# Query and key projection split into fp32r high and low parts for images 2 to 7, with the image-1 projection moved into the prologue and the last image's denominator and output steps reordered

A Trainium2 kernel in raw Bass, reviewed for correctness before it was run.

## The reference

~~~python
import numpy as np
import jax
import jax.numpy as jnp
def _softmax(x, axis=-1):
    return jax.nn.softmax(x, axis=axis)
def _gelu(x):
    return jax.nn.gelu(x, approximate=True)
def _silu(x):
    return jax.nn.silu(x)
def _sigmoid(x):
    return jax.nn.sigmoid(x)
def _layernorm(x, axis=-1, eps=1e-05):
    m = jnp.mean(x, axis=axis, keepdims=True)
    v = jnp.var(x, axis=axis, keepdims=True)
    return (x - m) / jnp.sqrt(v + eps)
def _scatter_add(tgt, idx, src, axis=0):
    return tgt.at[idx].add(src)
def _segment_sum(src, seg, n):
    return jax.ops.segment_sum(src, seg, n)
kernel_name = 'mk_conv_seq_d1_conv_nhwc128_r2_e515cf'
def setup_inputs(seed: int=0):
    np.random.seed(seed)
    _w = jnp.asarray
    def _rec_inputs():
        import jax
        import jax.numpy as jnp
        _gk = jax.random.key(seed)
        x = -0.0002928 + 1 * jax.random.normal(jax.random.fold_in(_gk, 1), (8, 32, 32, 64), jnp.float32)
        return x
    x = _rec_inputs()
    def _L0_conv_setup():
        import jax, jax.numpy as jnp
        import numpy as np
        GROUPS = 8
        EPS = 1e-05
        def group_norm(x, gamma, beta):
            B, H, W, C = x.shape
            g = GROUPS
            xg = x.reshape(B, H, W, g, C // g)
            mean = jnp.mean(xg, axis=(1, 2, 4), keepdims=True)
            var = jnp.var(xg, axis=(1, 2, 4), keepdims=True)
            xg = (xg - mean) / jnp.sqrt(var + EPS)
            return gamma * xg.reshape(B, H, W, C) + beta
        key = jax.random.key(seed)
        ks = jax.random.split(key, 6)
        B, H, W, C = (8, 32, 32, 64)
        s = 1.0 / np.sqrt(C)
        return {'x': jax.random.normal(ks[0], (B, H, W, C), jnp.float32), 'gamma': jnp.ones((C,), jnp.float32), 'beta': jnp.zeros((C,), jnp.float32), 'wq': jax.random.normal(ks[1], (C, C), jnp.float32) * s, 'bq': jnp.zeros((C,), jnp.float32), 'wk': jax.random.normal(ks[2], (C, C), jnp.float32) * s, 'bk': jnp.zeros((C,), jnp.float32), 'wv': jax.random.normal(ks[3], (C, C), jnp.float32) * s, 'bv': jnp.zeros((C,), jnp.float32), 'wp': jax.random.normal(ks[4], (C, C), jnp.float32) * s, 'bp': jnp.zeros((C,), jnp.float32)}
    _L0_conv_all = _L0_conv_setup()
    _L0_conv_in = {k: v for k, v in _L0_conv_all.items() if k in ('gamma', 'beta', 'wq', 'bq', 'wk', 'bk', 'wv', 'bv', 'wp', 'bp')}
    del _L0_conv_all
    return {'x': x, 'L0_conv_gamma': _L0_conv_in['gamma'], 'L0_conv_beta': _L0_conv_in['beta'], 'L0_conv_wq': _L0_conv_in['wq'], 'L0_conv_bq': _L0_conv_in['bq'], 'L0_conv_wk': _L0_conv_in['wk'], 'L0_conv_bk': _L0_conv_in['bk'], 'L0_conv_wv': _L0_conv_in['wv'], 'L0_conv_bv': _L0_conv_in['bv'], 'L0_conv_wp': _L0_conv_in['wp'], 'L0_conv_bp': _L0_conv_in['bp']}
def reference(x, L0_conv_gamma, L0_conv_beta, L0_conv_wq, L0_conv_bq, L0_conv_wk, L0_conv_bk, L0_conv_wv, L0_conv_bv, L0_conv_wp, L0_conv_bp):
    import jax
    import jax.numpy as jnp
    def _L0_conv_ref(x, gamma, beta, wq, bq, wk, bk, wv, bv, wp, bp):
        import jax, jax.numpy as jnp
        import numpy as np
        GROUPS = 8
        EPS = 1e-05
        def group_norm(x, gamma, beta):
            B, H, W, C = x.shape
            g = GROUPS
            xg = x.reshape(B, H, W, g, C // g)
            mean = jnp.mean(xg, axis=(1, 2, 4), keepdims=True)
            var = jnp.var(xg, axis=(1, 2, 4), keepdims=True)
            xg = (xg - mean) / jnp.sqrt(var + EPS)
            return gamma * xg.reshape(B, H, W, C) + beta
        B, H, W, C = x.shape
        scale = jnp.asarray(C, jnp.float32) ** (-0.5)
        xn = group_norm(x, gamma, beta)
        N = H * W
        xf = xn.reshape(B, N, C)
        q = xf @ wq + bq
        k = xf @ wk + bk
        v = xf @ wv + bv
        attn = jnp.einsum('bnc,bmc->bnm', q, k) * scale
        attn = jax.nn.softmax(attn, axis=-1)
        out = jnp.einsum('bnm,bmc->bnc', attn, v)
        out = out @ wp + bp
        return (xf + out).reshape(B, H, W, C)
    def _gn(v, G=32, eps=1e-05):
        B_, H_, W_, C_ = v.shape
        g = v.reshape(B_, H_, W_, G, C_ // G)
        m = jnp.mean(g, axis=(1, 2, 4), keepdims=True)
        s = jnp.var(g, axis=(1, 2, 4), keepdims=True)
        return ((g - m) / jnp.sqrt(s + eps)).reshape(v.shape)
    def _ln_c(v, eps=1e-06):
        m = jnp.mean(v, axis=-1, keepdims=True)
        s = jnp.var(v, axis=-1, keepdims=True)
        return (v - m) / jnp.sqrt(s + eps)
    def _ln_t(v, eps=1e-05):
        m = jnp.mean(v, axis=-1, keepdims=True)
        s = jnp.var(v, axis=-1, keepdims=True)
        return (v - m) / jnp.sqrt(s + eps)
    def _to_tokens(v):
        B_, H_, W_, C_ = v.shape
        return v.reshape(B_, H_ * W_, C_)
    def _from_tokens(t, like):
        return t.reshape(like.shape)
    x = _L0_conv_ref(x, L0_conv_gamma, L0_conv_beta, L0_conv_wq, L0_conv_bq, L0_conv_wk, L0_conv_bk, L0_conv_wv, L0_conv_bv, L0_conv_wp, L0_conv_bp)
    return x
_drawn_inputs = setup_inputs
def setup_inputs(seed=0):
    import zlib
    import numpy as np
    out = dict(_drawn_inputs(seed))
    spreads = {'L0_conv_gamma': (1.0, 0.2),
     'L0_conv_beta': (0.0, 0.1),
     'L0_conv_bq': (0.0, 0.562),
     'L0_conv_bk': (0.0, 0.8),
     'L0_conv_bv': (0.0, 0.1),
     'L0_conv_bp': (0.0, 0.1)}
    factors = {}
    for name, (base, spread) in spreads.items():
        noise = np.random.default_rng([zlib.crc32(name.encode()), seed]).standard_normal(out[name].shape)
        drawn = base * np.exp(spread * noise) if base else spread * noise
        out[name] = jnp.asarray(drawn.astype(out[name].dtype))
    for name, factor in factors.items():
        out[name] = (out[name] * factor).astype(out[name].dtype)
    return out
~~~

## The kernel before

This version passed the check below.

~~~python
import numpy as np
import concourse.bass as bass
from concourse import mybir
from contextlib import ExitStack
def attention_block(nc, x, bp, beta, packed_in, out):
    fp32 = mybir.dt.float32
    fp32r = mybir.dt.float32r
    ALU = mybir.AluOpType
    ACT = mybir.ActivationFunctionType
    AX = mybir.AxisListType
    BATCH, HEIGHT, WIDTH, C = x.shape
    PIXELS = HEIGHT * WIDTH
    P = 128
    T = PIXELS // P
    HALF = PIXELS // 2
    PAIRS = T // 2
    GROUPS = 4
    ROWS = P // GROUPS
    SCALE = float(C) ** -0.5
    EPS = 1e-5
    E_RING = 4
    RSTD_AT = 3
    WARM = (6, 2, 1, 7, 10, 2)
    DMA = 16
    MAX_MOVES = 4
    SCORE_MOVES = 2
    x_nat = x.rearrange("b h w c -> b (h w) c").rearrange("b (p t) c -> b p (t c)", p=P)
    out_nat = out.rearrange("b h w c -> b (h w) c").rearrange("b (p t) c -> b p (t c)", p=P)
    def in_all_partitions(v):
        return v.rearrange("(o c) -> o c", o=1).to_broadcast([P, C])
    ctx = ExitStack()
    with ctx:
        def sb(name, shape, dt=fp32):
            return ctx.enter_context(nc.sbuf_tensor(name, shape, dt))
        def ps(name, shape):
            return ctx.enter_context(nc.psum_tensor(name, shape, fp32))
        def sem(name):
            return ctx.enter_context(nc.semaphore(name))
        packed = sb("packed", [P, packed_in.shape[1]])
        identity = packed[:, 0:P]
        group_mean = packed[:, P:2 * P]
        w_qk = packed[:, 2 * P:3 * P]
        w_v_turned = packed[0:C, 3 * P:3 * P + C]
        w_p = packed[0:C, 3 * P + C:4 * P]
        gamma_col = packed[:, 4 * P:4 * P + 1]
        beta_col = packed[0:C, 4 * P + 1:4 * P + 2]
        bias_qk_in = packed[:, 4 * P + 2:4 * P + 3]
        bv_col = packed[0:C, 4 * P + 3:4 * P + 4]
        w_vp = sb("w_vp", [P, P])
        ones = sb("ones", [P, P])
        table_use = sb("table_use", [P, 1])
        beta_wide = sb("beta_wide", [C, P])
        bv_wide = sb("bv_wide", [C, P])
        bias_qk = sb("bias_qk", [P, 1])
        bp_all = sb("bp_all", [P, C])
        beta_all = sb("beta_all", [P, C])
        beta_bp = sb("beta_bp", [P, C])
        bias_out = sb("bias_out", [P, C])
        x_in = [sb(f"x_in{u}", [P, T * C]) for u in range(2)]
        x_T = sb("x_T", [P, HALF])
        xn_T = sb("xn_T", [P, HALF])
        bn6 = sb("bn6", [P, 6])
        part_means = bn6[:, 1:6:3]
        part_moments = bn6[:, 2:6:3]
        group_mean_of = sb("group_mean_of", [P, 1])
        mean_diff = sb("mean_diff", [P, 2])
        var_terms = sb("var_terms", [P, 4])
        var_eps = sb("var_eps", [P, 1])
        minus_half = sb("minus_half", [P, 1])
        rstd = sb("rstd", [P, 1])
        gain = sb("gain", [P, 1])
        diag = sb("diag", [C, 2, C])
        residual = sb("residual", [P, BATCH * T * C])
        centred = sb("centred", [P, T * C])
        scaled = sb("scaled", [P, T * C])
        hi = sb("hi", [P, PIXELS], fp32r)
        lo = sb("lo", [P, PIXELS], fp32r)
        queries_hi = [sb(f"queries_hi{u}", [P, PIXELS], fp32r) for u in range(2)]
        queries_lo = [sb(f"queries_lo{u}", [C + 1, PIXELS], fp32r) for u in range(2)]
        keys_hilo = [sb(f"keys_hilo{u}", [P, PIXELS], fp32r) for u in range(2)]
        keys_guard = [sb(f"keys_guard{u}", [C + 1, PIXELS], fp32r) for u in range(2)]
        values = [sb(f"values{u}", [P, T * C]) for u in range(2)]
        chunk_max = sb("chunk_max", [P, T])
        max_T = sb("max_T", [T, P], fp32r)
        probs = [sb(f"probs{k}", [P, PIXELS]) for k in range(E_RING)]
        prob_sum = [sb(f"prob_sum{u}", [P, PIXELS]) for u in range(2)]
        attn_T = sb("attn_T", [P, HALF])
        den_rows = sb("den_rows", [P, PIXELS // GROUPS])
        inv_den = sb("inv_den", [P, T])
        y_mul = sb("y_mul", [P, T * C])
        y_out = [sb(f"y_out{u}", [P, T * C]) for u in range(2)]
        scores = ps("scores", [P, PIXELS])
        wide = [ps(f"wide{k}", [P, PIXELS]) for k in range(2)]
        attn = ps("attn", [P, HALF])
        misc = ps("misc", [P, HALF])
        packed_loaded = sem("packed_loaded")
        rows_loaded = sem("rows_loaded")
        x_loaded = [sem(f"x_loaded{u}") for u in range(2)]
        max_stacks_moved = sem("max_stacks_moved")
        score_stacks_moved = sem("score_stacks_moved")
        max_placed = sem("max_placed")
        y_freed = [sem(f"y_freed{u}") for u in range(2)]
        ones_done = sem("ones_done")
        guard_done = sem("guard_done")
        half_done = sem("half_done")
        zeros_done = sem("zeros_done")
        wide_done = sem("wide_done")
        w_vp_made = sem("w_vp_made")
        blocks_done = sem("blocks_done")
        biases_made = sem("biases_made")
        biases_done = sem("biases_done")
        bias_out_done = sem("bias_out_done")
        queries_stacked = sem("queries_stacked")
        keys_stacked = sem("keys_stacked")
        max_row_made = sem("max_row_made")
        max_row_done = sem("max_row_done")
        xT_made = sem("xT_made")
        xT_copied = sem("xT_copied")
        bn_done = sem("bn_done")
        moments_done = sem("moments_done")
        mean_made = sem("mean_made")
        mean_done = sem("mean_done")
        diff_done = sem("diff_done")
        diff2_done = sem("diff2_done")
        var_made = sem("var_made")
        var_done = sem("var_done")
        rstd_done = sem("rstd_done")
        gain_done = sem("gain_done")
        xnT_done = sem("xnT_done")
        diag_done = sem("diag_done")
        coef_made = sem("coef_made")
        centred_done = sem("centred_done")
        scaled_done = sem("scaled_done")
        residual_done = sem("residual_done")
        qk_made = sem("qk_made")
        hi_done = sem("hi_done")
        lo_done = sem("lo_done")
        v_made = sem("v_made")
        values_done = sem("values_done")
        wide_made = sem("wide_made")
        max_done = sem("max_done")
        maxT_made = sem("maxT_made")
        maxT_done = sem("maxT_done")
        scores_made = sem("scores_made")
        exp_done = sem("exp_done")
        pv_done = sem("pv_done")
        sum_done = sem("sum_done")
        last_sum_done = sem("last_sum_done")
        attnT_done = sem("attnT_done")
        y_made = sem("y_made")
        sum_freed = sem("sum_freed")
        den_copied = sem("den_copied")
        den_turned = sem("den_turned")
        inv_done = sem("inv_done")
        y_mul_done = sem("y_mul_done")
        y_done = sem("y_done")
        def per_channel(ap):
            return ap.unsqueeze(1).to_broadcast([P, T, C])
        def pixels(ap):
            return ap.rearrange("p (t c) -> p t c", t=T)
        FIRST, LOOP_FROM, LOOP_TO = 0, 1, BATCH - 3
        def all_images(eng, prologue, image):
            prologue()
            image(FIRST, FIRST % 2, prior=False, nxt=True, after=True)
            with eng.Fori(LOOP_FROM, LOOP_TO, 2) as b:
                image(b, LOOP_FROM % 2, prior=True, nxt=True, after=True)
                image(b + 1, (LOOP_FROM + 1) % 2, prior=True, nxt=True, after=True)
            image(BATCH - 3, (BATCH - 3) % 2, prior=True, nxt=True, after=True)
            image(BATCH - 2, (BATCH - 2) % 2, prior=True, nxt=True, after=False)
            image(BATCH - 1, (BATCH - 1) % 2, prior=True, nxt=False, after=False)
        block = ctx.enter_context(nc.Block())
        @block.sync
        def _(sp):
            def load_x(b, u):
                sp.dma_start(x_in[u][:, :], x_nat[bass.ds(b, 1)].rearrange("o p f -> (o p) f")).then_inc(x_loaded[u], DMA)
            def move(to, of, moved):
                sp.dma_start(to.bitcast(fp32), of.bitcast(fp32)).then_inc(moved, DMA)
            def stack_for_scores(p, u):
                sp.wait_ge(lo_done, 2 * p + 2)
                move(keys_guard[u][0:C, :], hi[C:P, :], score_stacks_moved)
                move(queries_lo[u][0:C, :], lo[0:C, :], score_stacks_moved)
            def stack(p, u):
                sp.wait_ge(hi_done, 2 * p + 2)
                move(queries_hi[u][0:C, :], hi[0:C, :], max_stacks_moved)
                move(queries_hi[u][C:P, :], hi[0:C, :], max_stacks_moved)
                move(keys_hilo[u][0:C, :], hi[C:P, :], max_stacks_moved)
                sp.wait_ge(lo_done, 2 * p + 2)
                move(keys_hilo[u][C:P, :], lo[C:P, :], max_stacks_moved)
                stack_for_scores(p, u)
            def place_max(p, u):
                sp.wait_ge(maxT_done, p)
                sp.dma_start(queries_lo[u][C:C + 1, :].bitcast(fp32).rearrange("o (t q) -> o t q", t=T),
                             max_T[:, :].bitcast(fp32)).then_inc(max_placed, DMA)
            def store(b, u):
                sp.wait_ge(y_done, b + 1)
                sp.dma_start(out_nat[bass.ds(b, 1)].rearrange("o p f -> (o p) f"), y_out[u][:, :]).then_inc(y_freed[u], DMA)
            def prologue():
                load_x(0, 0)
                sp.dma_start(packed[:, :], packed_in).then_inc(packed_loaded, DMA)
                load_x(1, 1)
                sp.dma_start(bp_all[:, :], in_all_partitions(bp)).then_inc(rows_loaded, DMA)
                sp.dma_start(beta_all[:, :], in_all_partitions(beta)).then_inc(rows_loaded, DMA)
                stack_for_scores(0, 0)
            def image(b, u, prior, nxt, after):
                if after:
                    sp.wait_ge(centred_done, b + 1)
                    load_x(b + 2, u)
                if nxt:
                    stack(b + 1, 1 - u)
                    place_max(b + 1, 1 - u)
                if prior:
                    store(b - 1, 1 - u)
            all_images(sp, prologue, image)
            store(BATCH - 1, (BATCH - 1) % 2)
            for u in range(2):
                sp.wait_ge(y_freed[u], DMA * (BATCH // 2 + 1))
        @block.gpsimd
        def _(pool):
            def rstd_of(s):
                pool.wait_ge(var_done, s + 1)
                if not isinstance(s, int) or s > 0:
                    pool.wait_ge(gain_done, s)
                nc.gpsimd.tensor_tensor(rstd[:, :], var_eps[:, :], minus_half[:, :], ALU.pow).then_inc(rstd_done, 1)
            def prologue():
                nc.gpsimd.memset(minus_half[:, :], -0.5).then_inc(half_done, 1)
                pool.wait_ge(half_done, 1)
                for u in range(2):
                    nc.gpsimd.memset(keys_guard[u][C:C + 1, :].bitcast(fp32), -1.0).then_inc(guard_done, 1)
                    pool.wait_ge(guard_done, u + 1)
                rstd_of(0)
                rstd_of(1)
            def image(b, u, prior, nxt, after):
                if not nxt:
                    return
                for i in range(1, T):
                    pool.wait_ge(exp_done, 2 * T * b + 2 * i + 2)
                    if i == 1:
                        pool.wait_ge(sum_freed, b + 1)
                        first = probs[0]
                    else:
                        pool.wait_ge(sum_done, (T - 1) * b + i - 1)
                        first = prob_sum[u]
                    nc.gpsimd.tensor_tensor(prob_sum[u][:, :], first[:, :], probs[i % E_RING][:, :],
                                            ALU.add).then_inc(sum_done, 1)
                    if i == RSTD_AT and after:
                        rstd_of(b + 2)
            all_images(pool, prologue, image)
        @block.scalar
        def _(act):
            def copy_xT(s):
                act.wait_ge(xT_made, s + 1)
                act.wait_ge(xnT_done, s)
                nc.scalar.copy(x_T[:, :], misc[:, :]).then_inc(xT_copied, 1)
            def copy_values(p, u, made_in):
                act.wait_ge(v_made, p + 1)
                if not isinstance(p, int) or p >= 2:
                    act.wait_ge(pv_done, T * (p - 1))
                nc.scalar.copy(values[u][:, :], made_in[:, :]).then_inc(values_done, 1)
            def split_hi(p):
                for h in range(2):
                    act.wait_ge(qk_made, 2 * p + h + 1)
                    if h == 0 and (not isinstance(p, int) or p > 0):
                        if not isinstance(p, int) or p > 1:
                            act.wait_ge(max_stacks_moved, MAX_MOVES * DMA * (p - 1))
                        act.wait_ge(score_stacks_moved, SCORE_MOVES * DMA * p)
                    nc.scalar.activation(hi[:, h * HALF:(h + 1) * HALF], wide[0][:, h * HALF:(h + 1) * HALF],
                                         ACT.Identity, bias=bias_qk[:, 0:1]).then_inc(hi_done, 1)
            def copy_attn(b):
                act.wait_ge(pv_done, T * b + T)
                if not isinstance(b, int) or b > 0:
                    act.wait_ge(y_made, b)
                nc.scalar.copy(attn_T[:, :], attn[:, :]).then_inc(attnT_done, 1)
            def prologue():
                act.wait_ge(ones_done, 1)
                nc.scalar.activation(table_use[:, :], ones[:, 0:1], ACT.Exp)
                act.wait_ge(biases_done, 2)
                split_hi(0)
                act.wait_ge(hi_done, 2)
                for half in (slice(0, C), slice(C, P)):
                    nc.scalar.copy(queries_hi[0][half, :], hi[0:C, :]).then_inc(queries_stacked, 1)
                copy_values(0, 0, attn)
                copy_values(1, 1, attn)
                for h in range(2):
                    half = slice(h * HALF, (h + 1) * HALF)
                    act.wait_ge(max_row_made, h + 1)
                    nc.scalar.copy(queries_lo[0][C:C + 1, half], scores[C:C + 1, half]).then_inc(max_row_done, 1)
            def image(b, u, prior, nxt, after):
                if nxt:
                    split_hi(b + 1)
                for i in range(T):
                    for h in range(2):
                        act.wait_ge(scores_made, 2 * T * b + 2 * i + h + 1)
                        if i >= E_RING:
                            act.wait_ge(pv_done, T * b + i - E_RING + 1)
                            summed = max(i - E_RING, 1)
                            if nxt:
                                act.wait_ge(sum_done, (T - 1) * b + summed)
                            else:
                                act.wait_ge(last_sum_done, summed)
                        elif prior:
                            act.wait_ge(pv_done, T * b + i - E_RING + 1)
                            act.wait_ge(sum_done, (T - 1) * b + i - E_RING + 1)
                        nc.scalar.activation(probs[i % E_RING][:, h * HALF:(h + 1) * HALF],
                                             scores[:, h * HALF:(h + 1) * HALF], ACT.Exp,
                                             scale=SCALE).then_inc(exp_done, 1)
                    if i == 0 and prior:
                        copy_attn(b - 1)
                        if nxt:
                            copy_values(b + 1, 1 - u, misc)
                    if i == (1 if prior else 2) and after:
                        copy_xT(b + 2)
            all_images(act, prologue, image)
            copy_attn(BATCH - 1)
        @block.vector
        def _(dve):
            def has_prior(b):
                return not isinstance(b, int) or b > 0
            def part_statistics(s, turned=None):
                if turned is None:
                    dve.wait_ge(xT_copied, s - 1)
                    turned = x_T[:, :]
                else:
                    dve.wait_ge(xT_made, s + 1)
                if has_prior(s):
                    dve.wait_ge(var_made, s)
                nc.vector.bn_stats(bn6[:, :], turned).then_inc(bn_done, 1)
                dve.wait_ge(bn_done, s + 1)
                nc.vector.tensor_scalar(var_terms[:, 2:4], part_moments, 2.0 / HALF, EPS, ALU.mult,
                                        ALU.add).then_inc(moments_done, 1)
            def mean_differences(s):
                dve.wait_ge(mean_made, s + 1)
                nc.vector.reduce_sum(group_mean_of[:, :], misc[:, 0:2], AX.X).then_inc(mean_done, 1)
                dve.wait_ge(mean_done, s + 1)
                nc.vector.tensor_scalar(mean_diff[:, :], part_means, group_mean_of[:, 0:1], None,
                                        ALU.subtract).then_inc(diff_done, 1)
                dve.wait_ge(diff_done, s + 1)
                nc.vector.tensor_tensor(var_terms[:, 0:2], mean_diff[:, :], mean_diff[:, :],
                                        ALU.mult).then_inc(diff2_done, 1)
            def variance(s):
                dve.wait_ge(var_made, s + 1)
                nc.vector.reduce_sum(var_eps[:, :], misc[:, 0:4], AX.X).then_inc(var_done, 1)
            def normalise(s, turned=None):
                dve.wait_ge(rstd_done, s + 1)
                nc.vector.tensor_tensor(gain[:, :], rstd[:, :], gamma_col[:, :], ALU.mult).then_inc(gain_done, 1)
                dve.wait_ge(gain_done, s + 1)
                if has_prior(s):
                    dve.wait_ge(v_made, s)
                nc.vector.tensor_scalar(xn_T[:, :], x_T[:, :] if turned is None else turned, group_mean_of[:, 0:1],
                                        gain[:, 0:1], ALU.subtract, ALU.mult).then_inc(xnT_done, 1)
                if has_prior(s):
                    dve.wait_ge(coef_made, s)
                nc.vector.tensor_scalar(diag[:, 0, :], identity[0:C, 0:C], gain[0:C, 0:1], None, ALU.mult)
                nc.vector.tensor_scalar(diag[:, 1, :], identity[0:C, 0:C], group_mean_of[0:C, 0:1], None,
                                        ALU.mult).then_inc(diag_done, 1)
            def residual_of(s, u, at=0):
                dve.wait_ge(coef_made, s + 1)
                nc.vector.tensor_tensor(pixels(centred[:, :]), pixels(x_in[u][:, :]),
                                        per_channel(misc[:, at + C:at + 2 * C]), ALU.subtract).then_inc(centred_done, 1)
                dve.wait_ge(centred_done, s + 1)
                nc.vector.tensor_tensor(pixels(scaled[:, :]), pixels(centred[:, :]), per_channel(misc[:, at:at + C]),
                                        ALU.mult).then_inc(scaled_done, 1)
                dve.wait_ge(scaled_done, s + 1)
                nc.vector.tensor_tensor(pixels(residual[:, bass.ds(s * (T * C), T * C)]), pixels(scaled[:, :]),
                                        per_channel(bias_out[:, :]), ALU.add).then_inc(residual_done, 1)
            def split_lo_half(p, h):
                half = slice(h * HALF, (h + 1) * HALF)
                dve.wait_ge(hi_done, 2 * p + h + 1)
                if h == 0 and has_prior(p):
                    if not isinstance(p, int) or p > 1:
                        dve.wait_ge(max_stacks_moved, MAX_MOVES * DMA * (p - 1))
                    dve.wait_ge(score_stacks_moved, SCORE_MOVES * DMA * p)
                nc.vector.scalar_tensor_tensor(lo[:, half], wide[0][:, half], bias_qk[:, 0:1],
                                               hi[:, half].bitcast(fp32), ALU.add,
                                               ALU.subtract).then_inc(lo_done, 1)
            def reduce_chunk(p, j):
                dve.wait_ge(wide_made, T * p + j + 1)
                if j == 0 and isinstance(p, int) and p == 1:
                    dve.wait_ge(max_row_made, 2)
                elif j == 0 and has_prior(p):
                    dve.wait_ge(maxT_made, p - 1)
                nc.vector.reduce_max(chunk_max[:, j:j + 1], wide[j % 2][:, :], AX.X).then_inc(max_done, 1)
            def copy_maxT(p):
                dve.wait_ge(maxT_made, p)
                if not isinstance(p, int) or p > 1:
                    dve.wait_ge(max_placed, DMA * (p - 1))
                nc.vector.tensor_copy(max_T[:, :], misc[0:T, 0:P]).then_inc(maxT_done, 1)
            def copy_den(b):
                dve.wait_ge(sum_freed, b + 3)
                nc.vector.tensor_copy(den_rows[:, :], misc[:, 0:PIXELS // GROUPS]).then_inc(den_copied, 1)
            def invert(b):
                dve.wait_ge(den_turned, b + 1)
                turned = misc[:, 0:2 * P:ROWS].rearrange("p (k a c) -> p k a c", k=2, a=2)
                nc.vector.reciprocal(inv_den[:, :].rearrange("p (c k a) -> p k a c", c=2, k=2), turned).then_inc(inv_done, 1)
            def finish(b, u):
                dve.wait_ge(inv_done, b + 1)
                dve.wait_ge(y_made, b + 1)
                nc.vector.tensor_tensor(pixels(y_mul[:, :]), pixels(wide[1][:, 0:HALF]),
                                        inv_den[:, :].unsqueeze(2).to_broadcast([P, T, C]),
                                        ALU.mult).then_inc(y_mul_done, 1)
                dve.wait_ge(y_mul_done, b + 2)
                dve.wait_ge(y_freed[u], (b - u) * (DMA // 2) + DMA)
                nc.vector.tensor_tensor(y_out[u][:, :], y_mul[:, :], residual[:, bass.ds(b * (T * C), T * C)],
                                        ALU.add).then_inc(y_done, 1)
            def sum_probs(b, u, i):
                dve.wait_ge(exp_done, 2 * T * b + 2 * i + 2)
                if i == 1:
                    dve.wait_ge(sum_freed, b + 1)
                    first = probs[0]
                else:
                    dve.wait_ge(last_sum_done, i - 1)
                    first = prob_sum[u]
                nc.vector.tensor_tensor(prob_sum[u][:, :], first[:, :], probs[i % E_RING][:, :],
                                        ALU.add).then_inc(last_sum_done, 1)
            def prologue():
                nc.vector.memset(ones[:, :], 1.0).then_inc(ones_done, 1)
                nc.vector.memset(w_vp[:, :], 0.0).then_inc(zeros_done, 1)
                nc.vector.memset(mean_diff[:, :], 0.0).then_inc(sum_freed, 2)
                nc.vector.memset(y_mul[:, 0:1], 0.0).then_inc(y_mul_done, 1)
                for u in range(2):
                    nc.vector.memset(y_out[u][:, 0:1], 0.0).then_inc(y_freed[u], DMA)
                dve.wait_ge(packed_loaded, DMA)
                nc.vector.tensor_copy(beta_wide[:, :], beta_col.to_broadcast([C, P])).then_inc(wide_done, 1)
                nc.vector.tensor_copy(bv_wide[:, :], bv_col.to_broadcast([C, P])).then_inc(wide_done, 1)
                part_statistics(0, wide[1][:, 0:HALF])
                dve.wait_ge(w_vp_made, 1)
                dve.wait_ge(zeros_done, 1)
                for rows in (slice(0, C), slice(C, P)):
                    nc.vector.tensor_copy(w_vp[rows, rows], attn[rows, 0:C]).then_inc(blocks_done, 1)
                mean_differences(0)
                variance(0)
                dve.wait_ge(biases_made, 1)
                nc.vector.tensor_tensor(bias_qk[:, :], attn[:, 2 * C:2 * C + 1], bias_qk_in, ALU.add).then_inc(biases_done, 1)
                dve.wait_ge(rows_loaded, 2 * DMA)
                nc.vector.tensor_tensor(beta_bp[:, :], beta_all[:, :], bp_all[:, :], ALU.add).then_inc(biases_done, 1)
                normalise(0, wide[1][:, 0:HALF])
                dve.wait_ge(biases_done, 2)
                nc.vector.tensor_tensor(bias_out[:, :], attn[:, C:2 * C], beta_bp[:, :], ALU.add).then_inc(bias_out_done, 1)
                part_statistics(1, scores[:, 0:HALF])
                mean_differences(1)
                split_lo_half(0, 0)
                variance(1)
                split_lo_half(0, 1)
                dve.wait_ge(lo_done, 2)
                nc.vector.tensor_copy(keys_hilo[0][C:P, :], lo[C:P, :]).then_inc(keys_stacked, 1)
                nc.vector.tensor_copy(keys_hilo[0][0:C, :], hi[C:P, :]).then_inc(keys_stacked, 1)
                normalise(1, scores[:, 0:HALF])
                for j in range(T):
                    reduce_chunk(0, j)
            def image(b, u, prior, nxt, after):
                p, s, v = b + 1, b + 2, 1 - u
                if not nxt:
                    for i in range(1, T):
                        sum_probs(b, u, i)
                        if i == 1:
                            copy_den(b - 1)
                        if i == 2:
                            invert(b - 1)
                        if i == 4:
                            finish(b - 1, v)
                    return
                for h in range(2):
                    split_lo_half(p, h)
                if not prior:
                    dve.wait_ge(bias_out_done, 1)
                    residual_of(b, u)
                    residual_of(p, v, 2 * C)
                if after:
                    part_statistics(s)
                reduce_chunk(p, 0)
                if after:
                    mean_differences(s)
                reduce_chunk(p, 1)
                reduce_chunk(p, 2)
                if after:
                    variance(s)
                reduce_chunk(p, 3)
                if after:
                    normalise(s)
                reduce_chunk(p, 4)
                if prior:
                    copy_den(b - 1)
                reduce_chunk(p, 5)
                reduce_chunk(p, 6)
                if prior:
                    invert(b - 1)
                reduce_chunk(p, 7)
                copy_maxT(p)
                if prior:
                    finish(b - 1, v)
                if after:
                    residual_of(s, u)
            all_images(dve, prologue, image)
            copy_den(BATCH - 1)
            invert(BATCH - 1)
            finish(BATCH - 1, (BATCH - 1) % 2)
        @block.tensor
        def _(pe):
            def has_prior(b):
                return not isinstance(b, int) or b > 0
            def transpose_x(s, u, loads, to=misc):
                pe.wait_ge(x_loaded[u], loads)
                for tt in range(PAIRS):
                    last = nc.tensor.transpose(to[:, tt * P:(tt + 1) * P], x_in[u][:, tt * P:(tt + 1) * P],
                                               identity)
                last.then_inc(xT_made, 1)
            def group_means(s):
                pe.wait_ge(bn_done, s + 1)
                nc.tensor.matmul(misc[:, 0:2], group_mean, part_means, start=True,
                                 stop=True).then_inc(mean_made, 1)
            def group_variances(s):
                pe.wait_ge(moments_done, s + 1)
                pe.wait_ge(diff2_done, s + 1)
                nc.tensor.matmul(misc[:, 0:4], group_mean, var_terms[:, :], start=True,
                                 stop=True).then_inc(var_made, 1)
            def coefficients(s, at=0):
                pe.wait_ge(diag_done, s + 1)
                nc.tensor.matmul(misc[:, at:at + 2 * C], ones[0:C, :], diag[:, :, :].rearrange("p a c -> p (a c)"),
                                 start=True, stop=True).then_inc(coef_made, 1)
            def project_qk_half(p, tp):
                pe.wait_ge(xnT_done, p + 1)
                nc.tensor.matmul(wide[0][:, tp * HALF:(tp + 1) * HALF], w_qk[tp * C:(tp + 1) * C, :],
                                 xn_T[tp * C:(tp + 1) * C, :], start=True, stop=True).then_inc(qk_made, 1)
            def project_v(p, to=misc):
                for tt in range(PAIRS):
                    last = nc.tensor.matmul(to[:, tt * P:(tt + 1) * P], xn_T[:, tt * P:(tt + 1) * P], w_vp[:, :],
                                            start=True, stop=True)
                last.then_inc(v_made, 1)
            def max_chunk(p, u, j):
                if j == 0:
                    if isinstance(p, int) and p == 0:
                        pe.wait_ge(queries_stacked, 2)
                        pe.wait_ge(keys_stacked, 2)
                    else:
                        pe.wait_ge(max_stacks_moved, MAX_MOVES * DMA * p)
                    pe.wait_ge(lo_done, 2 * p + 2)
                elif j == 1:
                    if isinstance(p, int) and p == 0:
                        pe.wait_ge(xnT_done, 1)
                    elif not isinstance(p, int) or p > 1:
                        pe.wait_ge(y_mul_done, p - 1)
                else:
                    pe.wait_ge(max_done, T * p + j - 1)
                for h in range(2):
                    last = nc.tensor.matmul(wide[j % 2][:, h * HALF:(h + 1) * HALF],
                                            queries_hi[u][:, j * P:(j + 1) * P],
                                            keys_hilo[u][:, h * HALF:(h + 1) * HALF], start=True, stop=True)
                last.then_inc(wide_made, 1)
            def transpose_max(p):
                pe.wait_ge(max_done, T * p + T)
                nc.tensor.matmul(misc[0:T, 0:P], chunk_max[:, :], identity, start=True,
                                 stop=True).then_inc(maxT_made, 1)
            def turn_first_max(j):
                pe.wait_ge(max_done, j + 1)
                last = nc.tensor.matmul(scores[C:C + 1, j * P:(j + 1) * P], chunk_max[:, j:j + 1], identity,
                                        start=True, stop=True)
                if j % PAIRS == PAIRS - 1:
                    last.then_inc(max_row_made, 1)
            def score_tile(b, u, i):
                first_image = isinstance(b, int) and b == 0
                if i == 0:
                    pe.wait_ge(score_stacks_moved, SCORE_MOVES * DMA * (b + 1))
                    if not first_image:
                        pe.wait_ge(max_placed, DMA * b)
                for h in range(2):
                    half = slice(h * HALF, (h + 1) * HALF)
                    if i > 0:
                        pe.wait_ge(exp_done, 2 * T * b + 2 * i - 1 + h)
                    elif first_image:
                        pe.wait_ge(max_row_done, h + 1)
                    else:
                        pe.wait_ge(exp_done, 2 * T * b - 1 + h)
                    nc.tensor.matmul(scores[:, half], keys_hilo[u][:, i * P:(i + 1) * P], queries_hi[u][:, half],
                                     start=True, stop=False)
                    nc.tensor.matmul(scores[:, half], keys_guard[u][:, i * P:(i + 1) * P], queries_lo[u][:, half],
                                     start=False, stop=True).then_inc(scores_made, 1)
            def weigh_values(b, u, i):
                tp, tt = divmod(i, PAIRS)
                v = values[u][:, (2 * tt + tp) * C:(2 * tt + tp + 1) * C]
                pe.wait_ge(exp_done, 2 * T * b + 2 * i + 2)
                if i == 0:
                    pe.wait_ge(values_done, b + 1)
                    if has_prior(b):
                        pe.wait_ge(attnT_done, b)
                nc.tensor.matmul(attn[0:C, :], v, probs[i % E_RING][:, 0:HALF], start=(i == 0), stop=(i == T - 1),
                                 skip_group_check=True)
                nc.tensor.matmul(attn[C:P, :], v, probs[i % E_RING][:, HALF:PIXELS], start=(i == 0),
                                 stop=(i == T - 1), skip_group_check=True).then_inc(pv_done, 1)
            def turn_outcome(b):
                pe.wait_ge(attnT_done, b + 1)
                for tt in range(PAIRS):
                    last = nc.tensor.transpose(wide[1][:, tt * P:(tt + 1) * P], attn_T[:, tt * P:(tt + 1) * P], identity)
                last.then_inc(y_made, 1)
            def denominators(b, u, last_image=False):
                if last_image:
                    pe.wait_ge(last_sum_done, T - 1)
                else:
                    pe.wait_ge(sum_done, (T - 1) * (b + 1))
                n = PIXELS // GROUPS
                for g in range(GROUPS):
                    last = nc.tensor.matmul(misc[g * ROWS:(g + 1) * ROWS, 0:n], ones[:, 0:ROWS],
                                            prob_sum[u][:, g * n:(g + 1) * n], start=True, stop=True)
                last.then_inc(sum_freed, 1)
            def turn_denominators(b):
                pe.wait_ge(den_copied, b + 1)
                for k in range(2):
                    last = nc.tensor.transpose(misc[:, k * P:(k + 1) * P], den_rows[:, k * P:(k + 1) * P], identity)
                last.then_inc(den_turned, 1)
            def keep_warm(to, products):
                for _ in range(products):
                    nc.tensor.matmul(to[:, 0:P], ones[:, :], ones[:, :], start=True, stop=True)
            def prologue():
                pe.wait_ge(ones_done, 1)
                keep_warm(misc, WARM[0])
                pe.wait_ge(packed_loaded, DMA)
                transpose_x(0, 0, DMA, wide[1])
                for rows in (slice(0, C), slice(C, P)):
                    last = nc.tensor.matmul(attn[rows, 0:C], w_v_turned, w_p, start=True, stop=True)
                last.then_inc(w_vp_made, 1)
                keep_warm(misc, WARM[1])
                group_means(0)
                transpose_x(1, 1, DMA, scores)
                keep_warm(scores[:, HALF:], WARM[2])
                group_variances(0)
                pe.wait_ge(blocks_done, 2)
                pe.wait_ge(wide_done, 2)
                nc.tensor.matmul(attn[:, 2 * C:2 * C + 1], w_qk[0:C, :], beta_col, start=True, stop=True)
                nc.tensor.matmul(attn[:, C:2 * C], beta_wide[:, :], w_vp[0:C, 0:C], start=True, stop=False)
                nc.tensor.matmul(attn[:, C:2 * C], bv_wide[:, :], w_p, start=False, stop=True).then_inc(biases_made, 1)
                keep_warm(scores[:, HALF:], WARM[3])
                project_qk_half(0, 0)
                group_means(1)
                project_qk_half(0, 1)
                group_variances(1)
                pe.wait_ge(bias_out_done, 1)
                project_v(0, attn)
                pe.wait_ge(var_done, 2)
                coefficients(0)
                keep_warm(scores[:, HALF:], WARM[4])
                max_chunk(0, 0, 0)
                max_chunk(0, 0, 1)
                coefficients(1, 2 * C)
                pe.wait_ge(values_done, 1)
                for j in range(2, T):
                    keep_warm(attn, WARM[5])
                    turn_first_max(j - 2)
                    max_chunk(0, 0, j)
                project_v(1, attn)
                turn_first_max(T - 2)
                turn_first_max(T - 1)
            def last_image(b, u):
                v = 1 - u
                weigh_values(b - 1, v, T - 1)
                score_tile(b, u, 0)
                for i in range(1, T):
                    score_tile(b, u, i)
                    weigh_values(b, u, i - 1)
                    if i == 1:
                        pe.wait_ge(maxT_done, b)
                        denominators(b - 1, v)
                    if i == 3:
                        turn_denominators(b - 1)
                    if i == 4:
                        pe.wait_ge(y_mul_done, b)
                        turn_outcome(b - 1)
                weigh_values(b, u, T - 1)
                pe.wait_ge(inv_done, b)
                denominators(b, u, last_image=True)
                turn_denominators(b)
                pe.wait_ge(y_mul_done, b + 1)
                turn_outcome(b)
            def image(b, u, prior, nxt, after):
                if not nxt:
                    return last_image(b, u)
                p, s, v = b + 1, b + 2, 1 - u
                for tp in range(2):
                    project_qk_half(p, tp)
                score_tile(b, u, 0)
                if prior:
                    weigh_values(b - 1, v, T - 1)
                    pe.wait_ge(scaled_done, p + 1)
                    project_v(p)
                score_tile(b, u, 1)
                if after and prior:
                    pe.wait_ge(values_done, p + 1)
                    transpose_x(s, u, (b - u) * (DMA // 2) + 2 * DMA)
                score_tile(b, u, 2)
                weigh_values(b, u, 0)
                weigh_values(b, u, 1)
                if not prior:
                    pe.wait_ge(scaled_done, 2)
                    transpose_x(s, u, 2 * DMA)
                max_chunk(p, v, 0)
                if prior and after:
                    group_means(s)
                score_tile(b, u, 3)
                if not prior:
                    group_means(s)
                max_chunk(p, v, 1)
                score_tile(b, u, 4)
                max_chunk(p, v, 2)
                if after:
                    group_variances(s)
                weigh_values(b, u, 2)
                max_chunk(p, v, 3)
                weigh_values(b, u, 3)
                score_tile(b, u, 5)
                max_chunk(p, v, 4)
                if prior:
                    if after:
                        pe.wait_ge(var_done, s + 1)
                    else:
                        pe.wait_ge(values_done, p + 1)
                    denominators(b - 1, v)
                max_chunk(p, v, 5)
                score_tile(b, u, 6)
                max_chunk(p, v, 6)
                weigh_values(b, u, 4)
                if prior:
                    turn_denominators(b - 1)
                max_chunk(p, v, 7)
                score_tile(b, u, 7)
                weigh_values(b, u, 5)
                if prior:
                    pe.wait_ge(inv_done, b)
                else:
                    pe.wait_ge(var_done, s + 1)
                transpose_max(p)
                weigh_values(b, u, 6)
                if prior:
                    turn_outcome(b - 1)
                if after:
                    pe.wait_ge(maxT_done, p)
                    coefficients(s)
            all_images(pe, prologue, image)
def kernel(**inputs):
    import numpy as _np
    import concourse.bacc as _bacc
    from concourse import mybir as _mybir
    from concourse.bass_utils import run_bass_kernel_spmd as _run
    nc = _bacc.Bacc("TRN2", target_bir_lowering=False, num_devices=1)
    of = {name.removeprefix("L0_conv_"): _np.ascontiguousarray(a) for name, a in inputs.items()}
    channels = of["x"].shape[-1]
    width = channels // 8
    group = (_np.arange(2 * channels) % channels) // width
    identity = _np.eye(2 * channels, dtype=_np.float32)
    group_mean = (group[:, None] == group[None, :]).astype(_np.float32) / _np.float32(4 * width)
    weights = _np.concatenate([of["wq"], of["wk"], of["wv"].T, of["wp"]], axis=1)
    gamma2, beta2, bv2 = (_np.concatenate([of[name], of[name]])[:, None] for name in ("gamma", "beta", "bv"))
    bias_qk = _np.concatenate([of["bq"], of["bk"]])[:, None]
    of["packed"] = _np.concatenate([identity, group_mean, _np.concatenate([weights, weights]), gamma2, beta2,
                                    bias_qk, bv2], axis=1)
    arrays, args = {}, []
    for name in ("x", "bp", "beta", "packed"):
        arrays[f"in_{name}_dram"] = of[name]
        args.append(nc.dram_tensor(f"in_{name}_dram", of[name].shape, _mybir.dt.from_np(of[name].dtype),
                                   kind="ExternalInput").ap())
    shape = of["x"].shape
    out = nc.dram_tensor("out_0_dram", shape, _mybir.dt.float32, kind="ExternalOutput").ap()
    attention_block(nc, *args, out)
    r = _run(nc, [arrays], core_ids=[0])
    return r.results[0]["out_0_dram"]
~~~

## The change

The change replaces the fp32 query/key projection of images 2 to 7 with three fp32r products: high by high, low weights by high input, and high weights by low input, accumulated in PSUM. The weights are split once in the prologue. ScalarE rounds each normalised image into `xn_hi`, and VectorE forms the remainder in `xn_lo`. Image 1 keeps the fp32 product, but its projection now runs at the end of the prologue. In the last image, the previous image's denominators and output turn run earlier, and at the end the outcome is turned before the denominators so that PE does not idle.

~~~diff
--- before.py
+++ after.py
@@ -19,9 +19,10 @@
     SCALE = float(C) ** -0.5
     EPS = 1e-5
     E_RING = 4
     RSTD_AT = 3
-    WARM = (6, 2, 1, 7, 10, 2)
+    XN_HI_AT = 5
+    WARM = (6, 2, 1, 3, 8, 2)
     DMA = 16
     MAX_MOVES = 4
     SCORE_MOVES = 2
     x_nat = x.rearrange("b h w c -> b (h w) c").rearrange("b (p t) c -> b p (t c)", p=P)
@@ -46,8 +47,10 @@
         beta_col = packed[0:C, 4 * P + 1:4 * P + 2]
         bias_qk_in = packed[:, 4 * P + 2:4 * P + 3]
         bv_col = packed[0:C, 4 * P + 3:4 * P + 4]
         w_vp = sb("w_vp", [P, P])
+        w_qk_hi = sb("w_qk_hi", [P, P], fp32r)
+        w_qk_lo = sb("w_qk_lo", [P, P], fp32r)
         ones = sb("ones", [P, P])
         table_use = sb("table_use", [P, 1])
         beta_wide = sb("beta_wide", [C, P])
         bv_wide = sb("bv_wide", [C, P])
@@ -58,8 +61,10 @@
         bias_out = sb("bias_out", [P, C])
         x_in = [sb(f"x_in{u}", [P, T * C]) for u in range(2)]
         x_T = sb("x_T", [P, HALF])
         xn_T = sb("xn_T", [P, HALF])
+        xn_hi = sb("xn_hi", [P, HALF], fp32r)
+        xn_lo = sb("xn_lo", [P, HALF], fp32r)
         bn6 = sb("bn6", [P, 6])
         part_means = bn6[:, 1:6:3]
         part_moments = bn6[:, 2:6:3]
         group_mean_of = sb("group_mean_of", [P, 1])
@@ -106,8 +111,10 @@
         zeros_done = sem("zeros_done")
         wide_done = sem("wide_done")
         w_vp_made = sem("w_vp_made")
         blocks_done = sem("blocks_done")
+        w_qk_hi_done = sem("w_qk_hi_done")
+        w_qk_lo_done = sem("w_qk_lo_done")
         biases_made = sem("biases_made")
         biases_done = sem("biases_done")
         bias_out_done = sem("bias_out_done")
         queries_stacked = sem("queries_stacked")
@@ -126,8 +133,10 @@
         var_done = sem("var_done")
         rstd_done = sem("rstd_done")
         gain_done = sem("gain_done")
         xnT_done = sem("xnT_done")
+        xn_hi_done = sem("xn_hi_done")
+        xn_lo_done = sem("xn_lo_done")
         diag_done = sem("diag_done")
         coef_made = sem("coef_made")
         centred_done = sem("centred_done")
         scaled_done = sem("scaled_done")
@@ -250,8 +259,12 @@
             def copy_xT(s):
                 act.wait_ge(xT_made, s + 1)
                 act.wait_ge(xnT_done, s)
                 nc.scalar.copy(x_T[:, :], misc[:, :]).then_inc(xT_copied, 1)
+            def round_xn(s):
+                act.wait_ge(xnT_done, s + 1)
+                act.wait_ge(qk_made, 2 * s)
+                nc.scalar.copy(xn_hi[:, :], xn_T[:, :]).then_inc(xn_hi_done, 1)
             def copy_values(p, u, made_in):
                 act.wait_ge(v_made, p + 1)
                 if not isinstance(p, int) or p >= 2:
                     act.wait_ge(pv_done, T * (p - 1))
@@ -308,8 +321,10 @@
                         if nxt:
                             copy_values(b + 1, 1 - u, misc)
                     if i == (1 if prior else 2) and after:
                         copy_xT(b + 2)
+                    if i == XN_HI_AT and after:
+                        round_xn(b + 2)
             all_images(act, prologue, image)
             copy_attn(BATCH - 1)
         @block.vector
         def _(dve):
@@ -351,8 +366,12 @@
                     dve.wait_ge(coef_made, s)
                 nc.vector.tensor_scalar(diag[:, 0, :], identity[0:C, 0:C], gain[0:C, 0:1], None, ALU.mult)
                 nc.vector.tensor_scalar(diag[:, 1, :], identity[0:C, 0:C], group_mean_of[0:C, 0:1], None,
                                         ALU.mult).then_inc(diag_done, 1)
+            def split_xn(s):
+                dve.wait_ge(xn_hi_done, s - 1)
+                nc.vector.tensor_tensor(xn_lo[:, :], xn_T[:, :], xn_hi[:, :].bitcast(fp32),
+                                        ALU.subtract).then_inc(xn_lo_done, 1)
             def residual_of(s, u, at=0):
                 dve.wait_ge(coef_made, s + 1)
                 nc.vector.tensor_tensor(pixels(centred[:, :]), pixels(x_in[u][:, :]),
                                         per_channel(misc[:, at + C:at + 2 * C]), ALU.subtract).then_inc(centred_done, 1)
@@ -420,8 +439,9 @@
                     nc.vector.memset(y_out[u][:, 0:1], 0.0).then_inc(y_freed[u], DMA)
                 dve.wait_ge(packed_loaded, DMA)
                 nc.vector.tensor_copy(beta_wide[:, :], beta_col.to_broadcast([C, P])).then_inc(wide_done, 1)
                 nc.vector.tensor_copy(bv_wide[:, :], bv_col.to_broadcast([C, P])).then_inc(wide_done, 1)
+                nc.vector.tensor_copy(w_qk_hi[:, :], w_qk).then_inc(w_qk_hi_done, 1)
                 part_statistics(0, wide[1][:, 0:HALF])
                 dve.wait_ge(w_vp_made, 1)
                 dve.wait_ge(zeros_done, 1)
                 for rows in (slice(0, C), slice(C, P)):
@@ -434,8 +454,11 @@
                 nc.vector.tensor_tensor(beta_bp[:, :], beta_all[:, :], bp_all[:, :], ALU.add).then_inc(biases_done, 1)
                 normalise(0, wide[1][:, 0:HALF])
                 dve.wait_ge(biases_done, 2)
                 nc.vector.tensor_tensor(bias_out[:, :], attn[:, C:2 * C], beta_bp[:, :], ALU.add).then_inc(bias_out_done, 1)
+                dve.wait_ge(w_qk_hi_done, 1)
+                nc.vector.tensor_tensor(w_qk_lo[:, :], w_qk, w_qk_hi[:, :].bitcast(fp32),
+                                        ALU.subtract).then_inc(w_qk_lo_done, 1)
                 part_statistics(1, scores[:, 0:HALF])
                 mean_differences(1)
                 split_lo_half(0, 0)
                 variance(1)
@@ -448,15 +471,13 @@
                     reduce_chunk(0, j)
             def image(b, u, prior, nxt, after):
                 p, s, v = b + 1, b + 2, 1 - u
                 if not nxt:
+                    copy_den(b - 1)
+                    invert(b - 1)
                     for i in range(1, T):
                         sum_probs(b, u, i)
-                        if i == 1:
-                            copy_den(b - 1)
                         if i == 2:
-                            invert(b - 1)
-                        if i == 4:
                             finish(b - 1, v)
                     return
                 for h in range(2):
                     split_lo_half(p, h)
@@ -479,8 +500,10 @@
                 reduce_chunk(p, 4)
                 if prior:
                     copy_den(b - 1)
                 reduce_chunk(p, 5)
+                if after:
+                    split_xn(s)
                 reduce_chunk(p, 6)
                 if prior:
                     invert(b - 1)
                 reduce_chunk(p, 7)
@@ -516,11 +539,20 @@
                 pe.wait_ge(diag_done, s + 1)
                 nc.tensor.matmul(misc[:, at:at + 2 * C], ones[0:C, :], diag[:, :, :].rearrange("p a c -> p (a c)"),
                                  start=True, stop=True).then_inc(coef_made, 1)
             def project_qk_half(p, tp):
-                pe.wait_ge(xnT_done, p + 1)
-                nc.tensor.matmul(wide[0][:, tp * HALF:(tp + 1) * HALF], w_qk[tp * C:(tp + 1) * C, :],
-                                 xn_T[tp * C:(tp + 1) * C, :], start=True, stop=True).then_inc(qk_made, 1)
+                rows, half = slice(tp * C, (tp + 1) * C), slice(tp * HALF, (tp + 1) * HALF)
+                if isinstance(p, int) and p < 2:
+                    pe.wait_ge(xnT_done, p + 1)
+                    nc.tensor.matmul(wide[0][:, half], w_qk[rows, :], xn_T[rows, :], start=True,
+                                     stop=True).then_inc(qk_made, 1)
+                    return
+                if tp == 0:
+                    pe.wait_ge(xn_lo_done, p - 1)
+                nc.tensor.matmul(wide[0][:, half], w_qk_hi[rows, :], xn_hi[rows, :], start=True, stop=False)
+                nc.tensor.matmul(wide[0][:, half], w_qk_lo[rows, :], xn_hi[rows, :], start=False, stop=False)
+                nc.tensor.matmul(wide[0][:, half], w_qk_hi[rows, :], xn_lo[rows, :], start=False,
+                                 stop=True).then_inc(qk_made, 1)
             def project_v(p, to=misc):
                 for tt in range(PAIRS):
                     last = nc.tensor.matmul(to[:, tt * P:(tt + 1) * P], xn_T[:, tt * P:(tt + 1) * P], w_vp[:, :],
                                             start=True, stop=True)
@@ -645,36 +677,38 @@
                     turn_first_max(j - 2)
                     max_chunk(0, 0, j)
                 project_v(1, attn)
                 turn_first_max(T - 2)
+                project_qk_half(1, 0)
                 turn_first_max(T - 1)
+                project_qk_half(1, 1)
+                pe.wait_ge(w_qk_lo_done, 1)
             def last_image(b, u):
                 v = 1 - u
                 weigh_values(b - 1, v, T - 1)
+                pe.wait_ge(maxT_done, b)
+                denominators(b - 1, v)
                 score_tile(b, u, 0)
+                turn_denominators(b - 1)
                 for i in range(1, T):
                     score_tile(b, u, i)
                     weigh_values(b, u, i - 1)
                     if i == 1:
-                        pe.wait_ge(maxT_done, b)
-                        denominators(b - 1, v)
-                    if i == 3:
-                        turn_denominators(b - 1)
-                    if i == 4:
                         pe.wait_ge(y_mul_done, b)
                         turn_outcome(b - 1)
                 weigh_values(b, u, T - 1)
                 pe.wait_ge(inv_done, b)
                 denominators(b, u, last_image=True)
-                turn_denominators(b)
                 pe.wait_ge(y_mul_done, b + 1)
                 turn_outcome(b)
+                turn_denominators(b)
             def image(b, u, prior, nxt, after):
                 if not nxt:
                     return last_image(b, u)
                 p, s, v = b + 1, b + 2, 1 - u
-                for tp in range(2):
-                    project_qk_half(p, tp)
+                if prior:
+                    project_qk_half(p, 0)
+                    project_qk_half(p, 1)
                 score_tile(b, u, 0)
                 if prior:
                     weigh_values(b - 1, v, T - 1)
                     pe.wait_ge(scaled_done, p + 1)
@@ -685,16 +719,18 @@
                     transpose_x(s, u, (b - u) * (DMA // 2) + 2 * DMA)
                 score_tile(b, u, 2)
                 weigh_values(b, u, 0)
                 weigh_values(b, u, 1)
-                if not prior:
+                if prior:
+                    max_chunk(p, v, 0)
+                    if after:
+                        group_means(s)
+                    score_tile(b, u, 3)
+                else:
                     pe.wait_ge(scaled_done, 2)
                     transpose_x(s, u, 2 * DMA)
-                max_chunk(p, v, 0)
-                if prior and after:
-                    group_means(s)
-                score_tile(b, u, 3)
-                if not prior:
+                    score_tile(b, u, 3)
+                    max_chunk(p, v, 0)
                     group_means(s)
                 max_chunk(p, v, 1)
                 score_tile(b, u, 4)
                 max_chunk(p, v, 2)
~~~

## The check

The check is the build for the chip, then a run in the instruction-level simulator with its race detector on. The run must end, and the outputs must be finite and agree with the reference within bounds. The ways it can end:

A. it passes
B. a data race: two accesses to the same memory (SBUF, PSUM or DRAM) that nothing orders, a PSUM bank conflict among them
C. a semaphore race: a wait that different increments can meet, or an increment or clear that is not ordered with a wait and can change what the wait sees
D. deadlock or hang: instructions wait on each other for ever, whether the build finds the cycle, the simulator stops, or the run times out
E. NaN or inf turns up in an output or on the way
F. wrong values: finite, but they differ from the reference by more than the check allows
G. a read of memory that was never written or still holds another tile's data, or an access out of bounds
H. the build refuses the kernel: no space, an operand or instruction that the hardware rules do not allow, or a check of the builder such as low-precision accumulation
I. the chip stops the program with an error

## The review, before the run

**xn_hi, xn_lo and xn_T.** `round_xn(s)` runs for images 0 to 5, so s is 2..7 and `xn_hi_done` reaches 6. `split_xn(s)` waits for `s - 1`, and PE waits `xn_lo_done, p - 1`. For p = 2 that is 1, and for p = 7 in image 6 it is 6, made by `split_xn(7)` in image 5.
- `xn_hi` is overwritten after `act.wait_ge(qk_made, 2 * s)`, which means both halves of images 0..s-1 are projected. PE had already waited for `split_xn(s-1)`, so DVE's earlier read is covered too.
- `xn_lo` is overwritten only after `xn_hi_done`, which inherits the same order.
- `split_xn(s)` and `round_xn(s)` read `xn_T`. Before `normalise(s+1)` rewrites it, DVE passes `hi_done`, which leads back through `qk_made` to `xn_lo_done`. That closes the same-engine hazard as well.

**The doubtful spot: `v_made` does not cover every PE read of `xn_T`.** In the prologue `project_v(1, attn)` precedes `project_qk_half(1, 0)` and `(1, 1)`, so the `v_made >= 2` of `normalise(2)` does not cover their reads. However, DVE's image 0 begins with `split_lo_half(1, 1)`, which waits `hi_done >= 4`. ScalarE gives that only after `qk_made >= 4`, so both reads are finished.

**wide[0] in the prologue.** Its last use is `max_chunk(0, 0, 6)`. `turn_first_max(T - 2)` waits `max_done >= 7` just before the image-1 projection, so chunk 6 is reduced. Chunk 7 is in `wide[1]`, in other banks. `hi` is rewritten after PE has passed `queries_stacked` and `keys_stacked`, and after `score_stacks_moved >= 32`.

**Accumulation.** Each half of `wide[0]` is 512 fp32 columns, one bank. The three products use start, middle and stop with nothing else started in that bank between them. This matches the first-matmul rule in the Trainium skill's "PSUM — Partial Sum Buffer". Only the third product increments `qk_made`.

**Weights.** DVE waits `w_qk_hi_done` before forming `w_qk_lo`. PE waits `w_qk_lo_done` at the end of its prologue, before any fp32r projection.

**Deadlock around XN_HI_AT = 5.** ScalarE blocks after exp tile 5 for `xnT_done`. DVE's `normalise` needs chunk 3, which PE issues before score tile 5. It also needs Pool's `rstd_of`, which follows exp tile 3. Neither needs ScalarE past tile 5. PE reaches `max_chunk(p, v, 7)` with chunk 5 reduced, before DVE stops at `split_xn`. There is no cycle.

**Image 0.** `score_tile(3)` moves ahead of `max_chunk(1, 1, 0)`. It needs only exp tile 2, and `copy_xT(2)` already has its transposes. `group_means(2)` still waits `bn_done >= 3`, which follows the copy out of `misc`.

**Last image, b = 7.**
- `maxT_done >= 7` frees `misc`. `denominators(6)` waits `sum_done >= 49` and brings `sum_freed` to 2 + 7 = 9, the value `copy_den(6)` waits for.
- `turn_denominators(6)` follows score tile 0 and needs `den_copied >= 7`. DVE has no wait on a later PE step before that.
- `turn_outcome(6)` needs `y_mul_done >= 7`: one memset plus `finish(0..5)`. It also needs `attnT_done >= 7`.
- `finish(6)` after sum 2 needs `y_made >= 7`, available at PE's i = 1. Of DVE's sums, exp tile 4 needs only `last_sum_done >= 1`, and PE's turn at i = 1 needs no exp of this image after tile 0, so nothing circles.
- At the end `inv_done >= 7` frees `misc` and `y_mul_done >= 8` frees `wide[1]`. `turn_denominators(7)` waits for `copy_den(7)` at `sum_freed >= 10`.

**Shapes and space.** Both operands start at partition 0 or 64 with K = 64 and N = 512, as the fp32 form did. New SBUF is about 5 KiB per partition on roughly 115 KiB. Four semaphores are added.

**Numerics.** The dropped low-by-low product is second order. The same hi/lo idea already serves the scores.

**Least trust:** the fp32r products with K = 64 at partition 64, a form that existed here only in fp32, and the fp32r rounding in DVE's `tensor_copy` of the weights. Nothing shown forbids either.

A 90%, B 3%, C 1%, D 2%, E 0.5%, F 1.5%, G 0.5%, H 1.5%, I 0%.

Forecast: A.

## The result

The version passed the check.

## Which parts matter

Each of these was run through the same check:

- the change without its part at lines 520 to 654 (from `pe.wait_ge(xnT_done, p + 1)`) of the kernel before: deadlocked ("DeadlockException: Deadlock detected! / simulate(): machine quiescent with 21 timeline(s) still parked — deadlock: /   core 0 I-1112: parked on SemWait { wait: SyncWait { sync_type: semaphore, id: 146, ant_name: Some("hi_done"), wait_mode: sem_ge_imm, wait_value: Some(3), wait_reg: None }, receive_overhead_ns: 11 }")

## Why

The run passed, and one run with a part left out deadlocked. That second run settles one place; the rest below is reading.

**The image-1 projection (decided by a run).** The part left out starts at `pe.wait_ge(xnT_done, p + 1)` in `project_qk_half` and reaches the start of `last_image`. It therefore includes the prologue's `project_qk_half(1, 0)` and `project_qk_half(1, 1)`. The new guard in `image`, `if prior:` around both projections, lies after it and stayed.
- On PE, image 0 then comes after a prologue that made only two `qk_made` increments, and it skips its own projections.
- On ScalarE, image 0 opens with `split_hi(b + 1)`, before any exp tile, and waits for `qk_made >= 3`.
- On DVE, image 0 opens with `split_lo_half(1, 0)`, which waits `hi_done >= 3`.

DVE waits for ScalarE, and ScalarE waits for a product that PE never issues. The tool's `hi_done` with `wait_value: Some(3)` fits only that DVE wait. In the full version the prologue brings `qk_made` to 4.

**wide[0] in the prologue.** `turn_first_max(T - 2)` waits `max_done >= 7`, so chunk 6, the last in `wide[0]`, is reduced before the first projection of image 1. Placing that projection one line earlier would leave nothing between it and the read of chunk 6 (not run).

**xn_T after the move.** For the image-1 projection's reads of `xn_T`, the `v_made >= 2` of `normalise(2)` is not enough, since `project_v(1, attn)` precedes both projections. DVE has by then passed `hi_done >= 4` in `split_lo_half(1, 1)`, which needs `qk_made >= 4`.

**xn_hi and xn_lo.** For s = 2..7, `round_xn` waits `qk_made >= 2s`, so every earlier projection has ended. PE had waited `xn_lo_done, p - 1` before the fp32r ones, so DVE's earlier read of `xn_hi` is covered. A wait of `p - 2` would leave PE's read of the new remainder to an indirect order: `transpose_max`, one image earlier, waits for chunk 7, which DVE reduces after `split_xn` (not run).

**XN_HI_AT.** ScalarE waits for `xnT_done` after exp tile 5. `normalise` needs `rstd_done`, which Pool gives only after its sum of tile 3, and that sum waits for exp tile 3. With `XN_HI_AT = 2`, ScalarE would stop before exp tile 3 and close a cycle with Pool and DVE (not run).

**Accumulation.** Each half of `wide[0]` is one bank of 512 fp32 columns. The three products run start, middle, stop, and only the third increments `qk_made`. An increment on each would let ScalarE read partial sums (not run).

**Last image.** `maxT_done >= 7` frees `misc`. `denominators(6)` brings `sum_freed` to 2 + 7 = 9, which `copy_den(6)` awaits. `finish(6)` after sum 2 needs `y_made >= 7`, and PE issues that turn at i = 1. Of DVE's sums, exp tile 6 needs only `last_sum_done >= 2`, which precedes `finish`. Exp tile 7 waits for sum 3, behind `finish`, but PE's turn at i = 1 needs no exp of this image after tile 0, so nothing circles.

**Not settled.** No run shows the error margin, whether all three products are needed, or whether the other moved parts are needed. The run with the part left out stops in image 0, so it says nothing of the last image or of the fp32r path.

## On a chip

The pass leaves open whether a chip rounds to fp32r, and multiplies fp32r operands, as the simulator does; nothing shown covers that. The start, middle and stop flags over one bank agree with the accumulation rule in the Trainium skill's "PSUM — Partial Sum Buffer". Whether the shorter `WARM` counts and the reordering save time is also not shown.

## The review in hindsight

The forecast was right. The step that decided it was following the moved projection back to its old orderings. The review saw that `v_made` does not cover every PE read of `xn_T`. It closed the gap with `split_lo_half(1, 1)`, "which waits `hi_done >= 4`", traced back to `qk_made >= 4`. That is the same chain on which the run with the part left out hung, one half earlier, at 3.

One gap is real but harmless. The review never set the prologue's two calls against the new `if prior:` guard as a pair whose increments must total four by image 0. It used `qk_made >= 4` as given. Counting calls per image would have shown both halves of the edit to be necessary, which the run then showed for one of them.

Its place of least trust, the fp32r products with K = 64 at partition 64, did no harm in the simulator.

## What to carry to other kernels

When a first trip's work moves out of a loop body into a prologue, count the increments of its semaphore across both places: the guard that skips the work and the new call stand or fall together, and the run with the call missing hung in the first image.

Then list each buffer the moved instruction reads or writes, and find which later wait now proves it has ended, since an older semaphore on a neighbouring instruction may no longer imply it.

Where a product becomes several accumulating ones, check that only the first has the start flag, that no other group starts in that bank and those quadrants between them, and that the reader of the sum waits for a signal that covers the last one, such as its own or a later matmul's; the Trainium skill's "PSUM — Partial Sum Buffer" gives the rule for the first two.
